# A change to a kernel

A Trainium2 kernel in raw Bass for eight cores. Each change is traced through the code before it is run; then its result is given, and at the end why.

## The inputs

From the reference program:

~~~python
kernel_name = 'mk_macaron_d1_jaxref_1024_885aa4'
def setup_inputs(seed: int = 0):
    np.random.seed(seed)
    _w = jnp.asarray
    def _L0_attn_setup():
        import jax, jax.numpy as jnp
        import numpy as np
        D_MODEL = 1024
        D_STATE = 64
        EPS = 1e-05
        key = jax.random.key(seed)
        ks = jax.random.split(key, 10)
        B, L, M, S = (4, 4096, D_MODEL, D_STATE)
        s = 0.02
        return {'x': jax.random.normal(ks[0], (B, L, M), jnp.float32), 'A_log': jax.random.normal(ks[1], (1, 1, S), jnp.float32), 'Dmat': jax.random.normal(ks[2], (S, M), jnp.float32) * s, 'W_in': jax.random.normal(ks[3], (2 * M, M), jnp.float32) * s, 'b_in': jnp.zeros((2 * M,), jnp.float32), 'W_xp': jax.random.normal(ks[4], (S, M), jnp.float32) * s, 'b_xp': jnp.zeros((S,), jnp.float32), 'W_out': jax.random.normal(ks[5], (M, M), jnp.float32) * s, 'b_out': jnp.zeros((M,), jnp.float32), 'gamma': jnp.ones((M,), jnp.float32), 'beta': jnp.zeros((M,), jnp.float32)}
    _L0_attn_in = _L0_attn_setup()
    def _L0_ffn_setup():
        import jax, jax.numpy as jnp
        import numpy as np
        CAPACITY_FACTOR = 1.0
        def _route(token_inputs, Wg, capacity):
            dt = token_inputs.dtype
            logits = jnp.einsum('bnd,de->bne', token_inputs, Wg)
            gates = jax.nn.softmax(logits, axis=-1)
            expert_idx = jnp.argmax(gates, axis=-1)
            mask = jax.nn.one_hot(expert_idx, Wg.shape[1], dtype=dt)
            gate = jnp.sum(gates * mask, axis=-1)
            pos = jnp.cumsum(mask, axis=1) * mask - mask
            keep = mask * (pos < capacity).astype(dt)
            pos_oh = jax.nn.one_hot(pos.astype(jnp.int32), capacity, dtype=dt)
            dispatch = keep[..., None] * pos_oh
            combine = dispatch * gate[:, :, None, None]
            return (dispatch, combine)
        key = jax.random.key(seed)
        k1, k2, k3, k4 = jax.random.split(key, 4)
        B, N, D, E, H = (8, 2048, 1024, 8, 4096)
        return {'token_inputs': jax.random.normal(k1, (B, N, D), dtype=jnp.float32), 'Wg': jax.random.normal(k2, (D, E), dtype=jnp.float32) * 0.02, 'W1': jax.random.normal(k3, (E, D, H), dtype=jnp.float32) * 0.02, 'W2': jax.random.normal(k4, (E, H, D), dtype=jnp.float32) * 0.02}
    _L0_ffn_in = _L0_ffn_setup()
    _d = {
        "L0_attn_x": _L0_attn_in["x"],
        "L0_attn_A_log": _L0_attn_in["A_log"],
        "L0_attn_Dmat": _L0_attn_in["Dmat"],
        "L0_attn_W_in": _L0_attn_in["W_in"],
        "L0_attn_b_in": _L0_attn_in["b_in"],
        "L0_attn_W_xp": _L0_attn_in["W_xp"],
        "L0_attn_b_xp": _L0_attn_in["b_xp"],
        "L0_attn_W_out": _L0_attn_in["W_out"],
        "L0_attn_b_out": _L0_attn_in["b_out"],
        "L0_attn_gamma": _L0_attn_in["gamma"],
        "L0_attn_beta": _L0_attn_in["beta"],
        "L0_ffn_Wg": _L0_ffn_in["Wg"],
        "L0_ffn_W1": _L0_ffn_in["W1"],
        "L0_ffn_W2": _L0_ffn_in["W2"],
    }
    _x0 = _d["L0_attn_x"]
    _d["L0_attn_x"] = jax.random.normal(jax.random.fold_in(jax.random.key(seed), 1), (1, 16384, 1024), dtype=_x0.dtype)
    del _x0
    return _d
~~~

## The kernel

This version passes the check below. Parts that the changes do not touch are left out, as marked.

~~~python
import numpy as np
from contextlib import ExitStack
import concourse.bass as bass
import concourse.mybir as mybir
from concourse.bass_utils import run_bass_kernel_spmd
from concourse.bass_core_rust import IndirectOffsetOnAxis
F32 = mybir.dt.float32
BF16 = mybir.dt.bfloat16
U32 = mybir.dt.uint32
I32 = mybir.dt.int32
AF = mybir.ActivationFunctionType
ALU = mybir.AluOpType
AX = mybir.AxisListType
N_TOK = 16384
D = 1024
H = 4096
E = 8
CAP = N_TOK // E
NT = N_TOK // 128
NCH = N_TOK // 512
NQ = N_TOK // 512
NCORES = 8
SLICE_OF = (7, 6, 1, 0, 5, 4, 3, 2)
OWN = 28
EPS = 1e-5
# ... lines 26 to 29 left out
MAGIC = float(0x5F3759DF)
NXS = 144
CST = {}
CST_W = 0
# ... lines 34 to 38 left out
def yrow(gq):
    return 128 + (gq % 4) * 4096 + (gq // 4) * 512
def build():
    nc = bass.Bass("TRN2", target_bir_lowering=False, dynamic_dma_scratch_size=8192)
    def din(name, shape, dt=F32):
        return nc.dram_tensor(name, shape, dt, kind="ExternalInput").ap()
    def dram(name, shape, dt):
        return nc.dram_tensor(name, shape, dt).ap()
# ... lines 47 to 62 left out
    out_d = nc.dram_tensor("out", [CAP, D], F32, kind="ExternalOutput").ap()
# ... lines 64 to 71 left out
    with ExitStack() as ctx:
        base = 8448
        KB = 1024
        def at(name, shape, dt, off):
            return nc.alloc_sbuf_tensor_at(name, shape, dt, offset=base + off)
# ... lines 77 to 79 left out
        XGT = [at(f"XGT{i}", [128, 4096], BF16, (160 + 8 * i) * KB) for i in range(2)]
        XG = [at(f"XG{i}", [128, D], F32, (176 + 4 * i) * KB) for i in range(2)]
        XNB = [at(f"XNB{i}", [128, D], BF16, (184 + 2 * i) * KB) for i in range(2)]
        YO = [at(f"YO{i}", [128, D], BF16, (188 + 2 * i) * KB) for i in range(2)]
        XS = at("XS", [128, D], F32, 192 * KB)
        BETB = at("BETB", [128, D], F32, 196 * KB)
        Y1G = [at(f"Y1G{i}", [128, D], BF16, (200 + 2 * i) * KB) for i in range(2)]
        LOG = at("LOG", [128, 1024], F32, 204 * KB)
        pofs = [208 * KB]
        def small(name, w, dt=F32):
            n = w * (2 if dt == BF16 else 4)
            n = (n + 31) // 32 * 32
            t = at(name, [128, w], dt, pofs[0])
            pofs[0] += n
            return t
        CS_ = small("CST", CST_W)
        MX1 = small("MX1", NT)
        KG = small("KG", NT)
        SLOT = small("SLOT", NT, U32)
        SUTB = small("SUTB", 128, BF16)
        ONESB = small("ONESB", 128, BF16)
        IDB = small("IDB", 128, BF16)
        WGCB = small("WGCB", 256, BF16)
        GB = small("GB", 256, BF16)
        IDQ = [small(f"IDQ{i}", 4, U32) for i in range(2)]
        BN = small("BN", 12)
        MV = small("MV", 2)
        CAR = [small(f"CAR{i}", 8) for i in range(2)]
        BINPP = small("BINPP", 16)
        HBIN = small("HBIN", 16)
        AA = small("AA", 1)
        BXPM = small("BXPM", 32)
        BW = small("BW", 8)
        rT = [small(f"rT{i}", 4) for i in range(6)]
        rE = [small(f"rE{i}", 32) for i in range(3)]
        OHB = small("OHB", 32, BF16)
        assert base + pofs[0] <= 229368, base + pofs[0] - 229368
        XT = [at(f"XT{i}", [128, 4096], F32, (64 + 16 * i) * KB) for i in range(4)]
        SQ = at("SQ", [128, 384], F32, 128 * KB)
        WGC32 = at("WGC32", [128, 256], F32, 130 * KB)
        WGT = at("WGT", [128, 64], F32, 131 * KB)
        LGS1 = [at(f"LGS1_{i}", [128, 512], F32, (132 + 2 * i) * KB) for i in range(2)]
        TOKID = at("TOKID", [128, 128], U32, 136 * KB)
        SCI = at("SCI", [128, NT], U32, 137 * KB + 512)
        CSN = at("CSN", [128, 8], F32, 137 * KB)
        MVX = at("MVX", [128, 2 * NT], F32, 200 * KB)
        RSD = at("RSD", [128, NT], F32, 201 * KB)
        rN = [at(f"rN{i}", [128, NT], F32, 201 * KB + 512 * (i + 1)) for i in range(3)]
        WINT = at("WINT", [128, 8 * 2048], BF16, 0)
        WST = [at(f"WST{i}", [128, 2048], F32, (32 + 8 * i) * KB) for i in range(4)]
        WOUTN = at("WOUTN", [128, 8 * 1024], BF16, 32 * KB)
        WOUTT = at("WOUTT", [128, 8 * 1024], BF16, 48 * KB)
        X1 = [at("X1_0", [128, D], F32, 192 * KB), at("X1_1", [128, D], F32, 196 * KB)]
        XP = at("XP", [128, 8 * 512], BF16, 64 * KB)
        ZT = [at(f"ZT{i}", [128, 8 * 512], BF16, (72 + 8 * i) * KB) for i in range(2)]
        YS = at("YS", [128, 8 * 512], BF16, 88 * KB)
        US = [at(f"US{i}", [64, 512], F32, (96 + 2 * i) * KB) for i in range(2)]
        HF = [at(f"HF{i}", [64, 512], F32, (100 + 2 * i) * KB) for i in range(2)]
        HB = at("HB", [64, 512], BF16, 104 * KB)
        WXPT = at("WXPT", [128, 512], BF16, 105 * KB)
        LGS3 = at("LGS3", [128, 512], F32, 106 * KB)
        DMATB = at("DMATB", [64, D], BF16, 108 * KB)
        X1R = [at(f"X1R{i}", [128, D], F32, (110 + 4 * i) * KB) for i in range(2)]
        X2 = [at(f"X2_{i}", [128, D], F32, (118 + 4 * i) * KB) for i in range(2)]
        XN3 = at("XN3", [128, 16 * D], BF16, 128 * KB)
        l4 = 204 * KB
        CSC = at("CSC", [128, NT], F32, l4)
        FW = at("FW", [128, 8], F32, l4 + 512)
        VAR1 = at("VAR1", [128, 4], F32, l4 + 544)
        MUT = at("MUT", [128, 4], F32, l4 + 3968)
        S1 = at("S1", [128, 16], F32, l4 + 576)
        NS2 = at("NS2", [128, 16], F32, l4 + 640)
        RSD3 = at("RSD3", [128, 16], F32, l4 + 704)
        PT2 = at("PT2", [128, 16], F32, l4 + 768)
        KEPT2 = at("KEPT2", [128, 16], F32, l4 + 832)
        MX2 = at("MX2", [128, 16], F32, l4 + 896)
        LOG2 = at("LOG2", [128, 128], F32, l4 + 1024)
        OH2 = at("OH2", [128, 128], F32, l4 + 1536)
        CB = at("CB", [128, 8], F32, l4 + 2048)
# ... lines 159 to 163 left out
        IDXW = at("IDXW", [128, 56], U32, l4 + 3712)
        EXPJ = at("EXPJ", [128, 8], F32, l4 + 3936)
        BOUTB = at("BOUTB", [128, D], F32, 188 * KB)
        H2 = at("H2", [128, 32 * 256], BF16, 128 * KB)
        XR = XNB
# ... lines 169 to 171 left out
        PH = [ctx.enter_context(nc.psum_tensor(f"PH{i}", [128, 512], F32)) for i in range(2)]
        PT = [ctx.enter_context(nc.psum_tensor(f"PT{i}", [128, 512], F32)) for i in range(2)]
        PY = [ctx.enter_context(nc.psum_tensor(f"PY{i}", [128, 1024], F32)) for i in range(2)]
        PU = PY[0][:, 0:512]
        PL = PY[0][:, 512:1024]
        PHD = [PY[1][:, 0:512], PY[1][:, 512:1024]]
        def cst(name):
            a, b = CST[name]
            return CS_[:, a:b]
        def sem(name):
            return ctx.enter_context(nc.semaphore(name))
# ... lines 183 to 200 left out
        s_xn = sem("s_xn")
# ... lines 202 to 230 left out
        s_st1 = sem("s_st1")
# ... lines 232 to 251 left out
        s_xn3 = sem("s_xn3")
# ... lines 253 to 273 left out
        def _(sp):
# ... lines 275 to 282 left out
            sp.dma_start(out=BETB[:], in_=betb_d[:]).then_inc(s_betb, 16)
            sp.wait_ge(s_ids, 16 * NT)
            for g in range(2):
                sp.dma_start(out=IDQ[g][:],
# ... lines 287 to 289 left out
            for g in range(NQ):
                if g + 2 < NQ:
                    sp.wait_ge(s_xn, 4 * (g + 1))
                    sp.dma_start(out=IDQ[g % 2][:],
                                 in_=idt[yrow(g + 2):yrow(g + 2) + 512, :]
                                 .rearrange("(p j) o -> p (j o)", j=4)).then_inc(s_idq[g % 2], 16)
                if g < 24:
                    for _ in range(6):
                        if nxs >= 1:
                            sp.wait_ge(s_xsd, nxs)
                        src = xp_d[nxs * 128:(nxs + 1) * 128, :] if nxs < NT else \
                            win_d[(nxs - NT) * 128:(nxs - NT + 1) * 128, :]
                        sp.dma_start(out=XS[:], in_=src).then_inc(s_xs, 16)
                        nxs += 1
                if g == NQ - 1:
                    for t in range(2):
                        sp.wait_ge(s_xn, NT + t)
                        sp.dma_start(out=XG[t][:], in_=xp_d[t * 128:(t + 1) * 128, :]
                                     ).then_inc(s_x1ld[t], 16)
                    for dc in range(4):
                        sp.wait_ge(s_h, (NQ - 1) * 32 + 4 * (4 + dc + 1))
                        sp.wait_ge(s_c1[4 + dc], 16 * E)
                        sp.dma_start(out=WST[dc][:], in_=wint_d[:, dc * 2048:(dc + 1) * 2048]
# ... lines 313 to 317 left out
                for ps in range(2):
                    n = 2 * g + ps
                    for i in range(2):
                        yq = y1d[yrow(g):yrow(g) + 512, :].rearrange("(p j) d -> j p d", j=4)
                        sp.wait_ge(s_ye[i], n + 1)
                        sp.dma_start(out=yq[2 * ps + i], in_=YO[i][:]).then_inc(s_yst[i], 16)
                    if g == NQ - 1 and ps == 0:
                        for dc in range(4, 8):
# ... lines 326 to 329 left out
            def x_load(i):
                sp.wait_ge(s_x1, i - 1)
                sp.dma_start(out=XG[i % 2][:], in_=xp_d[i * 128:(i + 1) * 128, :]
                             ).then_inc(s_x1ld[i % 2], 16)
            def x1o_store(i):
                o = i - 4 * OWN
                sp.wait_ge(s_x1, i + 1)
                sp.dma_start(out=x1o[o * 128:(o + 1) * 128, :], in_=X1[i % 2][:]
                             ).then_inc(s_x1o[i % 2], 16)
            def x1r_load(o):
                sp.wait_ge(s_x1o[o % 2], 16 * (o // 2 + 1))
                if o >= 2:
                    sp.wait_ge(s_x2, 2 * (o - 2) + 2)
                sp.dma_start(out=X1R[o % 2][:], in_=x1o[o * 128:(o + 1) * 128, :]
                             ).then_inc(s_x1r[o % 2], 16)
            def x2_store(o):
                sp.wait_ge(s_x2, 2 * o + 2)
                sp.dma_start(out=x2o[o * 128:(o + 1) * 128, :], in_=X2[o % 2][:]
                             ).then_inc(s_x2st[o % 2], 16)
# ... lines 349 to 385 left out
            def xr_load(k):
                if k >= 2:
                    sp.wait_ge(s_t5, k - 1)
                sp.dma_start(out=XR[k % 2][:], in_=xg2[k * 128:(k + 1) * 128, :]
                             ).then_inc(s_xr[k % 2], 16)
            def v1_load(j, hb):
                if j == 0:
                    sp.wait_ge(s_p, 16 * NCH)
                    sp.wait_ge(s_yy, 32)
                else:
                    sp.wait_ge(s_h5, (j - 1) * 32 + 4 * (hb + 1))
                sp.dma_start(out=W1[hb][:], in_=w1b[(j * 8 + hb) * 128:(j * 8 + hb + 1) * 128, :]
                             ).then_inc(s_c1[hb], 16)
            def v2_load(j, hb):
                if j == 0:
                    sp.wait_ge(s_xn3, 16)
                    sp.wait_ge(s_rb, NCH)
                    sp.wait_ge(s_x2st[0], 16 * 8)
                    sp.wait_ge(s_x2st[1], 16 * 8)
                elif hb < 7:
                    sp.wait_ge(s_v2f, (j - 1) * 7 + hb + 1)
                else:
                    sp.wait_ge(s_y5, j)
                sp.dma_start(out=W2[hb][:], in_=w2b[(j * 8 + hb) * 128:(j * 8 + hb + 1) * 128, :]
                             ).then_inc(s_c2[hb], 16)
# ... lines 411 to 445 left out
        def _(g):
# ... lines 447 to 453 left out
            g.reg_mov(b_wrow, E * 1024 - 1)
            g.iota(TOKID[:], [[128, NT]], base=0, channel_multiplier=1).then_inc(s_tok, 1)
            g.dma_start(out=y1d[0:128, :], in_=zro_d[:]).then_inc(s_zpad, 16)
            g.dma_start(out=y2d[R2:R2 + 128, :], in_=zro_d[:]).then_inc(s_zpad, 16)
# ... lines 458 to 471 left out
            def gather(k):
                q = k // 4
                g.wait_ge(s_idq[q % 2], 16 * (q // 2 + 1))
                if k >= 2:
                    g.wait_ge(s_xn, k - 1)
                g.indirect_dma_start(out=XG[k % 2][:], out_offset=None, in_=xp_d[:],
                                     in_offset=IndirectOffsetOnAxis(IDQ[q % 2][:, k % 4:k % 4 + 1], 0),
                                     bounds_check=b_pad, oob_is_err=False
                                     ).then_inc(s_xg[k % 2], 16)
# ... lines 481 to 536 left out
            def add_bout(o):
                g.wait_ge(s_x1a, o + 1)
                g.tensor_tensor(X1R[o % 2][:], X1R[o % 2][:], BOUTB[:], ALU.add).then_inc(s_x1s, 1)
# ... lines 540 to 556 left out
            g.wait_ge(s_zx2, 16 * (R2 // 128))
            g.wait_ge(s_xn3, 16)
            for o in range(16):
                g.indirect_dma_start(out=xg2[:],
# ... lines 561 to 592 left out
        def _(t):
# ... lines 594 to 605 left out
            def rank(PX, n_pre):
                for tt in range(n_pre):
                    for u in range(tt + 1):
                        t.matmul(PX[:, tt * 8:tt * 8 + 8], SUTB[:] if u == tt else ONESB[:],
                                 OHB[:, u * 8:u * 8 + 8], start=(u == 0), stop=(u == tt))
                for u in range(4):
                    mm = t.matmul(PX[:, 32:40], ONESB[:], OHB[:, u * 8:u * 8 + 8],
                                  start=(u == 0), stop=(u == 3))
                return mm
# ... lines 615 to 640 left out
            def transpose(k):
                t.wait_ge(s_xn, k + 1)
                if k < NT:
                    pt = PT[k % 2]
                    if k >= 2:
                        t.wait_ge(s_xgt, k - 1)
                    else:
                        t.wait_ge(s_slot, NCH)
                else:
                    pt = PT[0]
                    t.wait_ge(s_xgt, k)
                pb = pt[:].bitcast(BF16)
                for dc in range(8):
                    mm = t.transpose(pb[:, dc * 128:(dc + 1) * 128],
                                     XNB[k % 2][:, dc * 128:(dc + 1) * 128], IDB[:])
                mm.then_inc(s_tp, 1)
            for k in range(4):
                transpose(k)
            for gq in range(NQ):
# ... lines 660 to 675 left out
                for ps in range(2):
# ... lines 677 to 697 left out
                    mm.then_inc(s_y, 1)
            t.wait_ge(s_g, 32 * NQ)
            t.wait_ge(s_win, 8)
            t.wait_ge(s_p3w, 32)
            t.wait_ge(s_ye[0], 64)
            t.wait_ge(s_ye[1], 64)
            def proj(c, ft):
                r = c * 16 + ft
                if r >= 2:
                    t.wait_ge(s_pj, r - 1)
                for dc in range(8):
                    mm = t.matmul(PH[r % 2][:],
                                  WINT[:, dc * 2048 + ft * 128:dc * 2048 + (ft + 1) * 128],
                                  XGT[c % 2][:, dc * 512:(dc + 1) * 512],
                                  start=(dc == 0), stop=(dc == 7))
                mm.then_inc(s_p, 1)
            def umm(c, ft):
                t.wait_ge(s_pj, c * 16 + ft + 1)
                if ft == 0 and c >= 1:
                    t.wait_ge(s_u, c)
                return t.matmul(PU[0:64, :], WXPT[:, ft * 64:(ft + 1) * 64],
                                XP[:, ft * 512:(ft + 1) * 512], start=(ft == 0), stop=(ft == 7))
# ... lines 720 to 733 left out
            for c in range(NCH + 1):
                prev = c - 1
                if c < NCH:
                    t.wait_ge(s_xgt, 4 * (NQ + c + 1))
                for ft in range(8):
                    if c < NCH:
# ... lines 740 to 742 left out
                    if c >= 1:
                        m = prev * 8 + ft
                        if ft == 0:
                            t.wait_ge(s_hb, c)
                            if prev > OWN:
                                t.wait_ge(s_x2, 8 * (prev - OWN))
                        if m >= 2:
                            t.wait_ge(s_ys, m - 1)
# ... lines 751 to 767 left out
                for ft in range(8, 16):
                    if c < NCH:
                        proj(c, ft)
                        if ft == 8:
                            umm(c, 7).then_inc(s_pu, 1)
                        if ft % 2 == 1 and c + 1 < NCH:
                            transpose(4 * (NQ + c + 1) + (ft - 9) // 2)
                        if c == 0 and ft == 10:
                            t.wait_ge(s_won, 16)
                            for mc in range(8):
                                for n in range(8):
                                    mm = t.matmul(PT[1][:, mc * 8:mc * 8 + 8],
                                                  WOUTN[:, n * 1024 + mc * 128:
                                                        n * 1024 + (mc + 1) * 128],
# ... lines 782 to 784 left out
                    if c >= 1:
# ... lines 786 to 796 left out
                        if ft == 15:
                            t.wait_ge(s_oh2, c)
                            rank(PT[1], 4 if prev >= OWN else 0).then_inc(s_px2, 1)
            def transpose5(k):
                t.wait_ge(s_xr[k % 2], 16 * (k // 2 + 1))
                if k >= 2:
                    t.wait_ge(s_xt5, k - 1)
                else:
                    t.wait_ge(s_rb, NCH)
                pb = PT[k % 2][:].bitcast(BF16)
                for dc in range(8):
                    mm = t.transpose(pb[:, dc * 128:(dc + 1) * 128],
                                     XR[k % 2][:, dc * 128:(dc + 1) * 128], IDB[:])
                mm.then_inc(s_t5, 1)
# ... lines 811 to 855 left out
        def _(s):
# ... lines 857 to 860 left out
            for c in range(NCH):
# ... lines 862 to 864 left out
                s.activation(LGS1[c % 2][:], PH[c % 2][:], AF.Copy).then_inc(s_lgs1, 1)
            def xgt_evict(k):
                gq, j = k // 4, k % 4
                s.wait_ge(s_tp, k + 1)
                pb = (PT[k % 2] if k < NT else PT[0])[:].bitcast(BF16)
                s.activation(XGT[gq % 2][:].rearrange("p (c t) -> p c t", t=512)
                             [:, :, j * 128:(j + 1) * 128],
                             pb.rearrange("p (c t) -> p c t", t=128), AF.Copy).then_inc(s_xgt, 1)
# ... lines 873 to 906 left out
            s.wait_ge(s_c2[5], 16 * E)
            def x1s(o):
                s.wait_ge(s_x1r[o % 2], 16 * (o // 2 + 1))
                s.wait_ge(s_st1, OWN + o // 4 + 1)
                s.activation(X1R[o % 2][:], X1R[o % 2][:], AF.Identity, scale=S1[:, o:o + 1],
                             bias=NS2[:, o:o + 1]).then_inc(s_x1a, 1)
            for c in range(NCH + 1):
                prev = c - 1
                ow = 4 * (prev - OWN)
                for ft in range(8):
# ... lines 917 to 926 left out
                for ft in range(8, 16):
                    if c < NCH:
# ... lines 929 to 938 left out
                            s.activation(US[c % 2][:], PU[0:64, :], AF.Identity,
                                         scale=cst("MSK")[0:64, c:c + 1],
                                         bias=BXPM[0:64, c:c + 1]).then_inc(s_u, 1)
                        if ft % 2 == 1 and c + 1 < NCH:
                            xgt_evict(4 * (NQ + c + 1) + (ft - 9) // 2)
                    if c >= 1 and ft == 10:
                        s.wait_ge(s_pl, c)
                        if c >= 2:
# ... lines 947 to 983 left out
        def _(v):
            nd = [0]
            def fin(ins):
                nd[0] += 1
                ins.then_inc(s_dv, 1)
            def fence():
                v.wait_ge(s_dv, nd[0])
            def e3(ap, n=4):
                return ap.rearrange("p (t e) -> p t e", e=8)
            def b_e(ap, n):
                return ap.unsqueeze(2).broadcast_to([128, n, 8])
            def b_t(ap, n):
                return ap.unsqueeze(1).broadcast_to([128, n, 8])
            def rsqrt(out, w, y, a):
                fin(v.tensor_scalar(a.bitcast(I32), w.bitcast(I32), 1, None, ALU.logical_shift_right))
                fence()
                fin(v.tensor_scalar(y.bitcast(I32), a.bitcast(I32), -1.0, MAGIC, ALU.mult, ALU.add))
                for it in range(3):
                    fence()
                    fin(v.tensor_tensor(a, y, y, ALU.mult))
                    fence()
                    fin(v.scalar_tensor_tensor(a, a, -0.5, w, ALU.mult, ALU.mult))
                    fence()
                    fin(v.scalar_tensor_tensor(out if it == 2 else y, a, 1.5, y, ALU.add, ALU.mult))
            v.wait_ge(s_cst, 16)
            v.wait_ge(s_sq, 16)
            fin(v.memset(WGC32[:], 0.0))
# ... lines 1011 to 1031 left out
            v.wait_ge(s_pre, 3)
            v.tensor_copy(BN[:, 0:1], BW[:, 0:1]).then_inc(s_pre, 1)
            ioe = e3(cst("IOE8"))
            def pick(L3, mx, moff):
                v.tensor_reduce(mx, L3, AX.X, ALU.max).then_inc(s_dv, 1)
                nd[0] += 1
                fence()
                fin(v.tensor_tensor(e3(rE[1][:]), L3, b_e(mx, 4), ALU.is_equal))
                fence()
                fin(v.tensor_tensor(e3(rE[1][:]), e3(rE[1][:]), ioe, ALU.mult))
                fence()
                fin(v.tensor_reduce(rT[0][:], e3(rE[1][:]), AX.X, ALU.min))
                fence()
                fin(v.tensor_scalar(rT[0][:], rT[0][:], moff, None, ALU.add))
                fence()
# ... lines 1047 to 1090 left out
            def stats(x):
                fin(v.bn_stats(BN[:, 0:6], x[:, 0:512]))
                fin(v.bn_stats(BN[:, 6:12], x[:, 512:1024]))
                fence()
            def x_tile(k):
                v.wait_ge(s_xg[k % 2], 16 * (k // 2 + 1))
                stats(XG[k % 2])
                fin(v.bn_aggr(MV[:], BN[:]))
                fence()
                fin(v.tensor_scalar(rT[0][:, 0:1], MV[:, 1:2], EPS, None, ALU.add))
                fence()
                rsqrt(rT[3][:, 0:1], rT[0][:, 0:1], rT[1][:, 0:1], rT[2][:, 0:1])
                fence()
                if k >= 2:
                    v.wait_ge(s_tp, k - 1)
                v.tensor_scalar(XNB[k % 2][:], XG[k % 2][:], MV[:, 0:1], rT[3][:, 0:1],
                                ALU.subtract, ALU.mult).then_inc(s_xn, 1)
                v.wait_ge(s_xn, k + 1)
            def c_x1(i):
                v.wait_ge(s_x1ld[i % 2], 16 * (i // 2 + 1))
                v.wait_ge(s_y1g[i % 2], 16 * (i // 2 + 1))
                if i - 2 >= 4 * OWN:
                    v.wait_ge(s_x1o[i % 2], 16 * ((i - 2 - 4 * OWN) // 2 + 1))
                v.scalar_tensor_tensor(X1[i % 2][:], Y1G[i % 2][:], KG[:, i:i + 1], XG[i % 2][:],
                                       ALU.mult, ALU.add).then_inc(s_x1, 1)
            def c_stats(i):
                v.wait_ge(s_x1, i + 1)
                stats(X1[i % 2])
            def c_chain(i):
                j = i % 4
                fin(v.bn_aggr(MV[:], BN[:]))
                fence()
                fin(v.tensor_copy(VAR1[:, j:j + 1], MV[:, 1:2]))
                fin(v.tensor_copy(MUT[:, j:j + 1], MV[:, 0:1]))
                fin(v.tensor_scalar(FW[:, 4 + j:5 + j], MV[:, 1:2], 1.0 + EPS, EPS * EPS,
                                    ALU.mult, ALU.add))
                fence()
                rsqrt(FW[:, j:j + 1], FW[:, 4 + j:5 + j], rT[4][:, 0:1], rT[5][:, 0:1])
                fence()
            def c_norm(i):
                k = NT + i
                v.wait_ge(s_tp, k - 1)
                v.tensor_scalar(XNB[k % 2][:], X1[i % 2][:], MV[:, 0:1], FW[:, i % 4:i % 4 + 1],
                                ALU.subtract, ALU.mult).then_inc(s_xn, 1)
                v.wait_ge(s_xn, k + 1)
            def c_tile(i):
                c_x1(i)
                c_stats(i)
                c_chain(i)
                c_norm(i)
            def c_fin(c):
                fin(v.tensor_scalar(rT[4][:], VAR1[:], EPS, None, ALU.add))
                fence()
                rsqrt(rT[3][:], rT[4][:], rT[5][:], rT[2][:])
                fence()
                fin(v.tensor_tensor(rT[2][:], FW[:, 4:8], FW[:, 0:4], ALU.mult))
                fence()
                last = v.scalar_tensor_tensor(CSC[:, c * 4:c * 4 + 4], rT[3][:], 1.0, rT[2][:],
                                              ALU.add, ALU.mult)
                if c >= OWN:
                    fin(last)
                    o = 4 * (c - OWN)
                    fin(v.tensor_scalar(S1[:, o:o + 4], rT[3][:], 1.0, None, ALU.add))
                    last = v.scalar_tensor_tensor(NS2[:, o:o + 4], MUT[:], -1.0, rT[3][:],
                                                  ALU.mult, ALU.mult)
                last.then_inc(s_st1, 1)
                v.wait_ge(s_st1, c + 1)
                fence()
            for k in range(4):
                x_tile(k)
            nxs = 0
            for gq in range(NQ):
                if gq < 24:
                    for _ in range(6):
                        v.wait_ge(s_xs, 16 * (nxs + 1))
                        if nxs < NT:
                            v.bn_stats(BN[:, 0:6], XS[:, 0:512]).then_inc(s_dv, 1)
                            nd[0] += 1
                            v.bn_stats(BN[:, 6:12], XS[:, 512:1024]).then_inc(s_xsd, 1)
                            fence()
                            v.wait_ge(s_xsd, nxs + 1)
# ... lines 1172 to 1181 left out
                if gq == 24:
# ... lines 1183 to 1191 left out
                    fence()
                    v.tensor_tensor(L8, L8, b_e(RSD[:], NT), ALU.mult).then_inc(s_kgi, 1)
                if gq == 27:
                    v.wait_ge(s_kge, 1)
# ... lines 1196 to 1200 left out
                                           ).then_inc(s_kge, 1)
                    v.wait_ge(s_kge, 2)
                for ps in range(2):
                    for i in range(2):
                        k = 4 * (gq + 1) + 2 * ps + i
                        if k < NT:
                            x_tile(k)
                        else:
                            c_tile(k - NT)
                    n = 2 * gq + ps
                    if gq == NQ - 1:
                        for dc in range(4 * ps, 4 * ps + 4):
                            v.wait_ge(s_wst[dc % 4], 16 * (dc // 4 + 1))
                            if dc == 0:
# ... lines 1215 to 1220 left out
                    if n >= 1:
                        v.wait_ge(s_yst[0], 16 * n)
                    v.tensor_copy(YO[0][:], PY[0][:]).then_inc(s_ye[0], 1)
            c_fin(0)
            v.wait_ge(s_aa, 2)
            v.wait_ge(s_c2[3], 16 * E)
            fin(v.memset(CAR[0][:], 0.0))
            fence()
            def x2_tile(o):
                for sub in range(2):
                    n = 2 * o + sub
                    v.wait_ge(s_yy, n + 1)
                    if sub == 0:
                        v.wait_ge(s_x1s, o + 1)
                        if o >= 2:
                            v.wait_ge(s_x2st[o % 2], 16 * (o // 2))
                        else:
                            v.wait_ge(s_c2[6], 16 * E)
                            v.wait_ge(s_c2[7], 16 * E)
                    v.tensor_tensor(X2[o % 2][:, sub * 512:(sub + 1) * 512], PHD[sub],
                                    X1R[o % 2][:, sub * 512:(sub + 1) * 512], ALU.add
                                    ).then_inc(s_x2, 1)
                v.wait_ge(s_x2, 2 * o + 2)
                stats(X2[o % 2])
                fin(v.bn_aggr(MV[:], BN[:]))
                fence()
                fin(v.tensor_scalar(rT[4][:, 0:1], MV[:, 1:2], EPS, None, ALU.add))
                fence()
                rsqrt(RSD3[:, o:o + 1], rT[4][:, 0:1], rT[5][:, 0:1], rT[2][:, 0:1])
                fence()
                v.tensor_scalar(XN3[:, o * D:(o + 1) * D], X2[o % 2][:], MV[:, 0:1],
                                RSD3[:, o:o + 1], ALU.subtract, ALU.mult).then_inc(s_xn3, 1)
                v.wait_ge(s_xn3, o + 1)
            def route_a(cc):
                own = cc >= OWN
                o = 4 * (cc - OWN)
                v.wait_ge(s_lt, cc + 1)
                pl = PT[1][:, 0:64].rearrange("p (t e) -> p t e", e=16)
                L3 = e3(LOG2[:, o * 8:o * 8 + 32] if own else rE[0][:])
                mx = MX2[:, o:o + 4] if own else rT[1][:]
                fin(v.tensor_tensor(L3, pl[:, :, 0:8], b_e(CSC[:, cc * 4:cc * 4 + 4], 4), ALU.mult))
                fence()
                fin(v.tensor_tensor(L3, L3, pl[:, :, 8:16], ALU.add))
                fence()
                fin(v.tensor_tensor(L3, L3, b_t(BW[:], 4), ALU.add))
                fence()
                pick(L3, mx, cst("MOFF")[:, cc:cc + 1])
                if own:
                    fin(v.tensor_tensor(e3(OH2[:, o * 8:o * 8 + 32]), ioe, b_e(rT[0][:], 4),
                                        ALU.is_equal))
                v.tensor_tensor(e3(OHB[:]), ioe, b_e(rT[0][:], 4), ALU.is_equal).then_inc(s_oh2, 1)
                v.wait_ge(s_oh2, cc + 1)
                fence()
            def route_b(cc):
                own = cc >= OWN
                o = 4 * (cc - OWN)
                v.wait_ge(s_px2, cc + 1)
                if own:
                    if cc == OWN:
                        fin(v.tensor_copy(CB[:], CAR[cc % 2][:]))
                    fin(v.tensor_tensor(e3(rE[2][:]), e3(PT[1][:, 0:32]), b_t(CAR[cc % 2][:], 4),
                                        ALU.add))
                    fence()
                    fin(v.tensor_tensor(rE[2][:], rE[2][:], OH2[:, o * 8:o * 8 + 32], ALU.mult))
                    fence()
                    fin(v.tensor_reduce(PT2[:, o:o + 4], e3(rE[2][:]), AX.X, ALU.add))
                    fence()
                    fin(v.tensor_scalar(KEPT2[:, o:o + 4], PT2[:, o:o + 4], float(CAP), None,
                                        ALU.is_lt))
                v.tensor_tensor(CAR[(cc + 1) % 2][:], CAR[cc % 2][:], PT[1][:, 32:40], ALU.add
                                ).then_inc(s_rb, 1)
                v.wait_ge(s_rb, cc + 1)
                fence()
            for c in range(NCH + 1):
# ... lines 1295 to 1298 left out
                for mc in range(8):
                    if c >= 1:
# ... lines 1301 to 1304 left out
                        if mc == 0 and c >= 2:
                            v.wait_ge(s_pl, c - 1)
                            if prev > OWN:
                                v.wait_ge(s_yy, 8 * (prev - OWN))
                        v.scalar_tensor_tensor(YS[:, mc * 512:(mc + 1) * 512],
                                               ZT[prev % 2][:, mc * 512:(mc + 1) * 512], 1.0,
                                               PHD[m % 2], ALU.add, ALU.mult).then_inc(s_ys, 1)
                    if more:
                        i = nx + mc // 4
                        if mc % 4 == 0:
                            c_x1(i)
                        elif mc % 4 == 1:
                            c_stats(i)
                        elif mc % 4 == 2:
                            c_chain(i)
                        else:
                            c_norm(i)
                if c < NCH:
                    v.wait_ge(s_u, c + 1)
                    init = 0.0 if c == 0 else HF[prev % 2][0:64, 511:512]
                    fin(v.tensor_tensor_scan(HF[c % 2][:], AA[0:64, :].broadcast_to([64, 512]),
                                             US[c % 2][:], init, ALU.mult, ALU.add))
# ... lines 1327 to 1331 left out
                    v.wait_ge(s_pg, 1)
                    v.tensor_copy(GB[:].rearrange("p (c e) -> p c e", e=32)[:, :, 0:8],
                                  e3(PT[1][:, 0:64])).then_inc(s_gb, 1)
                if more:
                    c_tile(nx + 2)
                if own:
                    x2_tile(4 * (prev - OWN))
                if c >= 1:
                    route_a(prev)
                if own:
                    x2_tile(4 * (prev - OWN) + 1)
                if more:
                    c_tile(nx + 3)
                    c_fin(c + 1)
                if own:
                    x2_tile(4 * (prev - OWN) + 2)
                    x2_tile(4 * (prev - OWN) + 3)
                if c >= 1:
                    route_b(prev)
            CF = CAR[NCH % 2]
            fin(v.tensor_scalar(f8[0][:], CB[:], float(CAP), None, ALU.min))
# ... lines 1353 to 1426 left out
def lay_out(inputs):
# ... lines 1428 to 1431 left out
    def chunks(a):
        return np.ascontiguousarray(a.reshape(8, 128, -1).transpose(1, 0, 2).reshape(128, -1))
    cst = np.zeros((128, CST_W), np.float32)
    def put(name, val):
        a, b = CST[name]
        cst[:, a:b] = val
# ... lines 1438 to 1445 left out
    put("IOE8", np.tile(np.arange(8) - 8, 4)[None])
    put("K256", np.tile((np.arange(7) + 1) * 256, 8)[None])
# ... lines 1448 to 1453 left out
    put("ALOG", np.tile(f["L0_attn_A_log"].reshape(64), 2)[:, None])
    put("BXP", np.tile(f["L0_attn_b_xp"].reshape(64), 2)[:, None])
# ... lines 1456 to 1490 left out
def kernel(**inputs):
    nc = build()
    in_maps = lay_out(inputs)
    res = run_bass_kernel_spmd(nc, in_maps, core_ids=list(range(NCORES)))
    out = np.concatenate([np.asarray(res.results[SLICE_OF.index(r)]["out"])
                          for r in range(NCORES)], axis=0)
    return out.reshape(1, N_TOK, D).astype(np.float32)
~~~

## The check

Each version is built for the chip and then run in the instruction-level simulator with its race detector on. The run must end, and the outputs must be finite and agree with the reference within bounds. A version can fail by a data race, a semaphore race, a deadlock, NaN or inf, wrong values, a read of memory that it has not written, or a refusal by the build. The simulator fills memory that was never written with NaN and refuses most reads of bytes that still belong to an earlier tile.

## Change 1, to the kernel above

~~~diff
--- before.py
+++ after.py
@@ -145,8 +145,9 @@
         l4 = 204 * KB
         CSC = at("CSC", [128, NT], F32, l4)
         FW = at("FW", [128, 8], F32, l4 + 512)
-        VAR1 = at("VAR1", [128, 4], F32, l4 + 544)
-        MUT = at("MUT", [128, 4], F32, l4 + 3968)
+        F4 = at("F4", [128, 8], F32, l4 + 544)
+        MVP = at("MVP", [128, 8], F32, l4 + 3968)
+        MVQ = at("MVQ", [128, 4], F32, l4 + 4000)
         S1 = at("S1", [128, 16], F32, l4 + 576)
         NS2 = at("NS2", [128, 16], F32, l4 + 640)
         RSD3 = at("RSD3", [128, 16], F32, l4 + 704)
@@ -303,7 +304,7 @@
                         nxs += 1
                 if g == NQ - 1:
                     for t in range(2):
-                        sp.wait_ge(s_xn, NT + t)
+                        sp.wait_ge(s_xn, NT - 1 + t)
                         sp.dma_start(out=XG[t][:], in_=xp_d[t * 128:(t + 1) * 128, :]
                                      ).then_inc(s_x1ld[t], 16)
                     for dc in range(4):
@@ -770,8 +771,8 @@
                         proj(c, ft)
                         if ft == 8:
                             umm(c, 7).then_inc(s_pu, 1)
-                        if ft % 2 == 1 and c + 1 < NCH:
-                            transpose(4 * (NQ + c + 1) + (ft - 9) // 2)
+                        if ft in (9, 10, 14, 15) and c + 1 < NCH:
+                            transpose(4 * (NQ + c + 1) + (9, 10, 14, 15).index(ft))
                         if c == 0 and ft == 10:
                             t.wait_ge(s_won, 16)
                             for mc in range(8):
@@ -907,7 +908,7 @@
             s.wait_ge(s_c2[5], 16 * E)
             def x1s(o):
                 s.wait_ge(s_x1r[o % 2], 16 * (o // 2 + 1))
-                s.wait_ge(s_st1, OWN + o // 4 + 1)
+                s.wait_ge(s_st1, 2 * OWN + o // 2 + 1)
                 s.activation(X1R[o % 2][:], X1R[o % 2][:], AF.Identity, scale=S1[:, o:o + 1],
                              bias=NS2[:, o:o + 1]).then_inc(s_x1a, 1)
             for c in range(NCH + 1):
@@ -939,8 +940,8 @@
                             s.activation(US[c % 2][:], PU[0:64, :], AF.Identity,
                                          scale=cst("MSK")[0:64, c:c + 1],
                                          bias=BXPM[0:64, c:c + 1]).then_inc(s_u, 1)
-                        if ft % 2 == 1 and c + 1 < NCH:
-                            xgt_evict(4 * (NQ + c + 1) + (ft - 9) // 2)
+                        if ft in (9, 10, 14, 15) and c + 1 < NCH:
+                            xgt_evict(4 * (NQ + c + 1) + (9, 10, 14, 15).index(ft))
                     if c >= 1 and ft == 10:
                         s.wait_ge(s_pl, c)
                         if c >= 2:
@@ -994,17 +995,23 @@
                 return ap.unsqueeze(2).broadcast_to([128, n, 8])
             def b_t(ap, n):
                 return ap.unsqueeze(1).broadcast_to([128, n, 8])
+            def rs_seed(w, y, a):
+                fin(v.tensor_scalar(a.bitcast(I32), w.bitcast(I32), 1, None, ALU.logical_shift_right))
+                fence()
+                fin(v.tensor_scalar(y.bitcast(I32), a.bitcast(I32), -1.0, MAGIC, ALU.mult, ALU.add))
+                fence()
+            def rs_step(out, w, y, a):
+                fin(v.tensor_tensor(a, y, y, ALU.mult))
+                fence()
+                fin(v.scalar_tensor_tensor(a, a, -0.5, w, ALU.mult, ALU.mult))
+                fence()
+                fin(v.scalar_tensor_tensor(out, a, 1.5, y, ALU.add, ALU.mult))
+                fence()
             def rsqrt(out, w, y, a):
-                fin(v.tensor_scalar(a.bitcast(I32), w.bitcast(I32), 1, None, ALU.logical_shift_right))
-                fence()
-                fin(v.tensor_scalar(y.bitcast(I32), a.bitcast(I32), -1.0, MAGIC, ALU.mult, ALU.add))
-                for it in range(3):
-                    fence()
-                    fin(v.tensor_tensor(a, y, y, ALU.mult))
-                    fence()
-                    fin(v.scalar_tensor_tensor(a, a, -0.5, w, ALU.mult, ALU.mult))
-                    fence()
-                    fin(v.scalar_tensor_tensor(out if it == 2 else y, a, 1.5, y, ALU.add, ALU.mult))
+                rs_seed(w, y, a)
+                rs_step(y, w, y, a)
+                rs_step(y, w, y, a)
+                rs_step(out, w, y, a)
             v.wait_ge(s_cst, 16)
             v.wait_ge(s_sq, 16)
             fin(v.memset(WGC32[:], 0.0))
@@ -1116,46 +1123,61 @@
             def c_stats(i):
                 v.wait_ge(s_x1, i + 1)
                 stats(X1[i % 2])
-            def c_chain(i):
+            def ts(ap):
+                return ap.rearrange("p (t s) -> p t s", s=2)
+            def c_aggr(i):
                 j = i % 4
-                fin(v.bn_aggr(MV[:], BN[:]))
-                fence()
-                fin(v.tensor_copy(VAR1[:, j:j + 1], MV[:, 1:2]))
-                fin(v.tensor_copy(MUT[:, j:j + 1], MV[:, 0:1]))
-                fin(v.tensor_scalar(FW[:, 4 + j:5 + j], MV[:, 1:2], 1.0 + EPS, EPS * EPS,
+                fin(v.bn_aggr(MVP[:, 2 * j:2 * j + 2], BN[:]))
+                fence()
+            def c_seed(i):
+                j = 2 * (i % 4)
+                var = ts(MVP[:, j:j + 4])[:, :, 1]
+                fin(v.tensor_scalar(ts(FW[:, j:j + 4])[:, :, 0], var, 1.0 + EPS, EPS * EPS,
                                     ALU.mult, ALU.add))
-                fence()
-                rsqrt(FW[:, j:j + 1], FW[:, 4 + j:5 + j], rT[4][:, 0:1], rT[5][:, 0:1])
+                fin(v.tensor_scalar(ts(FW[:, j:j + 4])[:, :, 1], var, EPS, None, ALU.add))
+                fence()
+                rs_seed(FW[:, j:j + 4], rT[4][:], rT[5][:])
+                rs_step(rT[4][:], FW[:, j:j + 4], rT[4][:], rT[5][:])
+            def c_root(i):
+                j = 2 * (i % 4)
+                rs_step(rT[4][:], FW[:, j:j + 4], rT[4][:], rT[5][:])
+                rs_step(F4[:, j:j + 4], FW[:, j:j + 4], rT[4][:], rT[5][:])
+            def c_scales(i):
+                j = 2 * (i % 4)
+                f1 = ts(F4[:, j:j + 4])[:, :, 0]
+                f2 = ts(F4[:, j:j + 4])[:, :, 1]
+                fin(v.tensor_tensor(rT[2][:, 0:2], ts(FW[:, j:j + 4])[:, :, 0], f1, ALU.mult))
+                fence()
+                last = v.scalar_tensor_tensor(CSC[:, i:i + 2], f2, 1.0, rT[2][:, 0:2],
+                                              ALU.add, ALU.mult)
+                if i >= 4 * OWN:
+                    fin(last)
+                    o = i - 4 * OWN
+                    fin(v.tensor_scalar(S1[:, o:o + 2], f2, 1.0, None, ALU.add))
+                    last = v.scalar_tensor_tensor(NS2[:, o:o + 2], ts(MVP[:, j:j + 4])[:, :, 0],
+                                                  -1.0, f2, ALU.mult, ALU.mult)
+                last.then_inc(s_st1, 1)
+                v.wait_ge(s_st1, i // 2 + 1)
                 fence()
             def c_norm(i):
                 k = NT + i
+                j = 2 * (i % 4)
                 v.wait_ge(s_tp, k - 1)
-                v.tensor_scalar(XNB[k % 2][:], X1[i % 2][:], MV[:, 0:1], FW[:, i % 4:i % 4 + 1],
+                v.tensor_scalar(XNB[k % 2][:], X1[i % 2][:], MVP[:, j:j + 1], F4[:, j:j + 1],
                                 ALU.subtract, ALU.mult).then_inc(s_xn, 1)
                 v.wait_ge(s_xn, k + 1)
-            def c_tile(i):
+            def c_pair(i):
                 c_x1(i)
+                c_x1(i + 1)
                 c_stats(i)
-                c_chain(i)
+                c_aggr(i)
+                c_stats(i + 1)
+                c_aggr(i + 1)
+                c_seed(i)
+                c_root(i)
+                c_scales(i)
                 c_norm(i)
-            def c_fin(c):
-                fin(v.tensor_scalar(rT[4][:], VAR1[:], EPS, None, ALU.add))
-                fence()
-                rsqrt(rT[3][:], rT[4][:], rT[5][:], rT[2][:])
-                fence()
-                fin(v.tensor_tensor(rT[2][:], FW[:, 4:8], FW[:, 0:4], ALU.mult))
-                fence()
-                last = v.scalar_tensor_tensor(CSC[:, c * 4:c * 4 + 4], rT[3][:], 1.0, rT[2][:],
-                                              ALU.add, ALU.mult)
-                if c >= OWN:
-                    fin(last)
-                    o = 4 * (c - OWN)
-                    fin(v.tensor_scalar(S1[:, o:o + 4], rT[3][:], 1.0, None, ALU.add))
-                    last = v.scalar_tensor_tensor(NS2[:, o:o + 4], MUT[:], -1.0, rT[3][:],
-                                                  ALU.mult, ALU.mult)
-                last.then_inc(s_st1, 1)
-                v.wait_ge(s_st1, c + 1)
-                fence()
+                c_norm(i + 1)
             for k in range(4):
                 x_tile(k)
             nxs = 0
@@ -1201,12 +1223,12 @@
                                            ).then_inc(s_kge, 1)
                     v.wait_ge(s_kge, 2)
                 for ps in range(2):
-                    for i in range(2):
-                        k = 4 * (gq + 1) + 2 * ps + i
-                        if k < NT:
-                            x_tile(k)
-                        else:
-                            c_tile(k - NT)
+                    k = 4 * (gq + 1) + 2 * ps
+                    if k < NT:
+                        x_tile(k)
+                        x_tile(k + 1)
+                    else:
+                        c_pair(k - NT)
                     n = 2 * gq + ps
                     if gq == NQ - 1:
                         for dc in range(4 * ps, 4 * ps + 4):
@@ -1221,7 +1243,6 @@
                     if n >= 1:
                         v.wait_ge(s_yst[0], 16 * n)
                     v.tensor_copy(YO[0][:], PY[0][:]).then_inc(s_ye[0], 1)
-            c_fin(0)
             v.wait_ge(s_aa, 2)
             v.wait_ge(s_c2[3], 16 * E)
             fin(v.memset(CAR[0][:], 0.0))
@@ -1242,15 +1263,19 @@
                                     ).then_inc(s_x2, 1)
                 v.wait_ge(s_x2, 2 * o + 2)
                 stats(X2[o % 2])
-                fin(v.bn_aggr(MV[:], BN[:]))
-                fence()
-                fin(v.tensor_scalar(rT[4][:, 0:1], MV[:, 1:2], EPS, None, ALU.add))
-                fence()
-                rsqrt(RSD3[:, o:o + 1], rT[4][:, 0:1], rT[5][:, 0:1], rT[2][:, 0:1])
-                fence()
-                v.tensor_scalar(XN3[:, o * D:(o + 1) * D], X2[o % 2][:], MV[:, 0:1],
-                                RSD3[:, o:o + 1], ALU.subtract, ALU.mult).then_inc(s_xn3, 1)
-                v.wait_ge(s_xn3, o + 1)
+                fin(v.bn_aggr(MVQ[:, 2 * (o % 2):2 * (o % 2) + 2], BN[:]))
+                fence()
+            def x2_pair(o):
+                x2_tile(o)
+                x2_tile(o + 1)
+                fin(v.tensor_scalar(rT[4][:, 0:2], ts(MVQ[:])[:, :, 1], EPS, None, ALU.add))
+                fence()
+                rsqrt(RSD3[:, o:o + 2], rT[4][:, 0:2], rT[5][:, 0:2], rT[2][:, 0:2])
+                for t in range(2):
+                    v.tensor_scalar(XN3[:, (o + t) * D:(o + t + 1) * D], X2[t][:],
+                                    MVQ[:, 2 * t:2 * t + 1], RSD3[:, o + t:o + t + 1],
+                                    ALU.subtract, ALU.mult).then_inc(s_xn3, 1)
+                v.wait_ge(s_xn3, o + 2)
             def route_a(cc):
                 own = cc >= OWN
                 o = 4 * (cc - OWN)
@@ -1310,15 +1335,22 @@
                                                ZT[prev % 2][:, mc * 512:(mc + 1) * 512], 1.0,
                                                PHD[m % 2], ALU.add, ALU.mult).then_inc(s_ys, 1)
                     if more:
-                        i = nx + mc // 4
-                        if mc % 4 == 0:
-                            c_x1(i)
-                        elif mc % 4 == 1:
-                            c_stats(i)
-                        elif mc % 4 == 2:
-                            c_chain(i)
+                        if mc < 2:
+                            c_x1(nx + mc)
+                        elif mc < 4:
+                            c_stats(nx + mc - 2)
+                            c_aggr(nx + mc - 2)
+                        elif mc == 4:
+                            c_seed(nx)
+                        elif mc == 5:
+                            c_root(nx)
+                        elif mc == 6:
+                            c_scales(nx)
+                            c_norm(nx)
                         else:
-                            c_norm(i)
+                            c_norm(nx + 1)
+                if more:
+                    c_pair(nx + 2)
                 if c < NCH:
                     v.wait_ge(s_u, c + 1)
                     init = 0.0 if c == 0 else HF[prev % 2][0:64, 511:512]
@@ -1332,20 +1364,12 @@
                     v.wait_ge(s_pg, 1)
                     v.tensor_copy(GB[:].rearrange("p (c e) -> p c e", e=32)[:, :, 0:8],
                                   e3(PT[1][:, 0:64])).then_inc(s_gb, 1)
-                if more:
-                    c_tile(nx + 2)
                 if own:
-                    x2_tile(4 * (prev - OWN))
+                    x2_pair(4 * (prev - OWN))
                 if c >= 1:
                     route_a(prev)
                 if own:
-                    x2_tile(4 * (prev - OWN) + 1)
-                if more:
-                    c_tile(nx + 3)
-                    c_fin(c + 1)
-                if own:
-                    x2_tile(4 * (prev - OWN) + 2)
-                    x2_tile(4 * (prev - OWN) + 3)
+                    x2_pair(4 * (prev - OWN) + 2)
                 if c >= 1:
                     route_b(prev)
             CF = CAR[NCH % 2]
~~~

### Trace

1. The hunks in order.
 - Tiles: VAR1 and MUT go. F4 (l4+544, 32 B), MVP (l4+3968, 32 B) and MVQ (l4+4000, 16 B) come.
 - SP: the XG[t] reload waits `s_xn` NT-1+t, not NT+t.
 - Tensor and Scalar: `transpose` and `xgt_evict` move from ft 9, 11, 13, 15 to 9, 10, 14, 15.
 - Scalar `x1s`: the `s_st1` target becomes 2*OWN+o//2+1.
 - Vector `rsqrt`: split into `rs_seed` and `rs_step`, each ending in a fence.
 - Vector: `c_chain` and `c_fin` become `c_aggr`, `c_seed`, `c_root`, `c_scales`; `c_tile` becomes `c_pair`.
 - Vector: the NQ loop calls `c_pair`; `c_fin(0)` goes; `x2_pair` arrives.
 - Vector main loop: the mc stages change, and `c_pair(nx+2)` stands before the scan.

2. Bytes. FW ends at l4+544, F4 runs 544 to 576, and S1 starts at 576. EXPJ ends at 3936+32=3968, MVP runs to 4000, MVQ to 4016. The small area starts at l4+4096. Lines 159 to 163 are left out, so a tile there on 3984 to 4016 cannot be excluded; the printed offsets show none. LOG covers the whole 4 KB. CSC is now written inside gq=31, not after the loop. The last printed LOG work is at gq 24 to 27, and Vector waits `s_kge` 2 there. FW was already written at gq=31, so the region is dead by then.

3. XG reload. Can SP overwrite XG early? XG[0]'s last expert tile is k=126, whose normalisation lifts `s_xn` to 127 = NT-1. XG[1] is last read by k=127, count 128 = NT. The new targets 127 and 128 match exactly. The old target 129 for t=1 would need `c_norm(0)`, which now follows `c_x1(1)`; the edit removes that cycle.

4. Newton chain. `c_seed` fills FW[:, j:j+4] as (v·(1+eps)+eps², v+eps) per tile and fences. `rs_seed` and one step go into rT[4]; `c_root` takes two more steps, the last into F4: three in all, as before. Between mc 4 and mc 5 only the YS instruction runs, which does not touch rT. rT tiles are four wide. In `rs_step(y, w, y, a)` the in-place write is elementwise. Every dependent pair is fenced, which matters because the Trainium skill's VectorE page says the drain does not make a same-engine read-after-write safe.

5. Values. For i%4=1, j=2: `c_norm` reads MVP[:, 2] (mean) and F4[:, 2], the first root of tile 1. For i%4=3, j=6, the same in the second half. `c_scales` gets even i only, so j is 0 or 4. CSC = (f2+1)·(w1·f1), S1 = f2+1, NS2 = -mean·f2: the old formulas. All operands are [128,2], some with step 2, in SBUF at partition 0.

6. Statistics buffers. `c_aggr(i)` fences before `c_stats(i+1)` rewrites BN. X1 has two slots, and the pair has opposite parity. Does `c_x1(i+1)` destroy a live X1? Its slot last held i-1, whose `c_norm` ended with a wait on `s_xn`, and for owned tiles `s_x1o` covers the store.

7. `s_st1`. One increment per pair, so pair i gives i//2+1. For o=0, i=112, the count is 57 = 2*28+1; for o=15, i=126, it is 64 = 56+7+1. NS2 carries the increment after S1 on the same engine, as the old code had it. No other printed wait uses `s_st1`.

8. Can the earlier `c_pair(nx+2)` deadlock with Tensor? `c_norm(nx+3)` waits `s_tp` NT+nx+2, so transpose NT+nx+1 must be done. That is now at ft 10. It waits `s_xgt` NT+nx+1, the eviction of NT+nx, which Scalar does at ft 9. Within the ft 10 iteration the transpose stands ahead of the `if c >= 1` part. Scalar's ft 10 eviction likewise precedes its `s_pl` wait. The exact `s_yy` placement is left out.

9. Scan after the pair. The scan needs `s_u` c+1, given by Scalar from umm(c,7) at Tensor's ft 8. Its product HB is needed at ft 0 of the next trip. The latter does not stand before the transposes at ft 9 and 10. At c=0 the W_out work follows the ft 10 transpose, and GB still follows the scan area. No cycle there.

10. Route order. `route_a` now follows two X2 tiles rather than one. Formerly Tensor had to reach `s_lt` with one tile consumed; now two are. `rank` waits `s_oh2` at ft 15 after the transposes, which lie in PT[0] while `rank` uses PT[1]. The transposes at 14 and 15 need only `c_norm(nx+2)` and `c_norm(nx+3)`, done before the X2 work.

11. The mc stages. At c=0, nx taken as 4 (its line is left out): `c_norm(4)` waits `s_tp` NT+3, given in gq=31. At a middle trip, `c_norm(nx+1)` waits for the previous trip's ft 15 transpose, issued before its `rank`; Vector has already passed `route_b`, which waits on that `rank`. On the last trip `more` is presumably false and no transpose is issued.

12. SP and GpSimd order. `c_x1(nx+3)` now precedes the first two X2 tiles of the trip. Does its load sit behind a wait on those? `x_load(nx+3)` itself waits `s_x1` nx+2, met by `c_x1(nx+1)`. The order among `x_load`, `x1r_load`, `x2_store`, `y1_gather` and `add_bout` is in left-out lines, so a hidden cycle remains possible, without printed evidence.

13. `x2_pair`. Tiles o and o+1 use X2[0] and X2[1], MVQ columns 0-1 and 2-3. XN3 reads X2[t] with o even, so t matches. `x2_tile(o+2)` rewrites X2[0] only after `s_xn3` o+2 and the store wait. X1R for o and o+1 waits on X2 tiles of the previous pair, already added. The final `s_xn3` is 16, as its consumers expect.

14. Weighing: no fault follows from the printed lines. The riskiest new access is `c_x1(nx+3)` with `c_norm(nx+3)` ahead of the X2 work; the ft 10 transpose and the ft 9 eviction close its printed part. The remaining doubt is a deadlock through the unseen SP or GpSimd order. The forecast is a pass.

Verdict before the run: it passes the check (chance of passing: 80 in 100).

### Result

The version passed the check. It also gave the right result on a Trainium2 chip.

## Why change 1 passed

A near version deadlocked:

~~~text
DeadlockException: Deadlock detected!
simulate(): machine quiescent with 5 timeline(s) still parked — deadlock:
  Core 0: SP waits for DVE, DVE waits for SP.
  Core 0: SP is stuck at I-853 (EventSemaphore, just before kernel.py:308): s_xn (Sem123) is 128 and must be >= 129. DVE I-51225 (TensorScalarPtr, kernel.py:1166) would add 1, but comes 46 instructions after I-51179, where DVE is stuck; 127 more instructions would add to it.
  Core 0: DVE is stuck at I-51179 (EventSemaphore, just before kernel.py:1121): s_x1ld1 (Sem182) is 0 and must be >= 16. SP I-854 (DMACopy, kernel.py:308) would add 16, but comes 1 instruction after I-853, where SP is stuck; 63 more instructions would add to it.
[cut]
~~~

From that version to this one:

~~~diff
--- before.py
+++ after.py
@@ -305,5 +305,5 @@
                 if g == NQ - 1:
                     for t in range(2):
-                        sp.wait_ge(s_xn, NT + t)
+                        sp.wait_ge(s_xn, NT - 1 + t)
                         sp.dma_start(out=XG[t][:], in_=xp_d[t * 128:(t + 1) * 128, :]
                                      ).then_inc(s_x1ld[t], 16)
@@ -1365,8 +1365,9 @@
                     v.tensor_copy(GB[:].rearrange("p (c e) -> p c e", e=32)[:, :, 0:8],
                                   e3(PT[1][:, 0:64])).then_inc(s_gb, 1)
+                if own:
+                    x2_pair(4 * (prev - OWN))
                 if c >= 1:
                     route_a(prev)
                 if own:
-                    x2_pair(4 * (prev - OWN))
                     x2_pair(4 * (prev - OWN) + 2)
                 if c >= 1:
~~~

The place most likely to break was the reload of `XG[t]` at `g == NQ - 1`. Vector's `c_pair` now issues `c_x1(i)` and `c_x1(i + 1)` before either `c_norm`, so `c_x1(1)` waits for `s_x1ld[1]` while `s_xn` stands at 128.

The near version kept `sp.wait_ge(s_xn, NT + t)`. For t=1 that asks for 129, whose increment comes from `c_norm(0)`, behind the stuck wait. The message shows this: SP at I-853 with `s_xn` 128 of 129, DVE at I-51179 with `s_x1ld1` 0 of 16, and DVE I-51225, which would add the one, 46 instructions later.

The passing line, `sp.wait_ge(s_xn, NT - 1 + t)`, asks for 127 and 128. Tile 126 is the last expert reader of `XG[0]` and tile 127 of `XG[1]`; their `x_tile` increments give exactly those counts, so each load is released without overwriting a live tile. The old kernel could ask for 129 because `c_tile(0)` finished its `c_norm` before `c_x1(1)`.

The rule comes from the code and the message: a wait must not need an increment that its own waiter's signal holds back. The near version also placed the first `x2_pair` after `route_a`; its run stopped before that part, so the effect of that order is not run.

The trace in hindsight. Step 3 decided it: it recounted 127 and 128 and named the cycle through 129 that the near version's message shows. Step 7 is false in "No other printed wait uses `s_st1`": Vector itself has `v.wait_ge(s_st1, i // 2 + 1)` in `c_scales`. The count agrees with step 7's own formula, so nothing changes. Step 10 says too much with "need only": `transpose(k)` also has `t.wait_ge(s_xgt, k)`, so the transposes at ft 14 and 15 also wait for Scalar's evictions at ft 10 and 14, and the latter follows Scalar's `s_pl` wait. Steps 2, 8, 11 and 12 leaned on left-out lines: tiles near l4+3984, the place of the `s_yy` work, `nx` and `more`, and the SP and GpSimd order. The passing run settles their doubts for the simulator, and the right result on the chip speaks for that run.

To carry over. When two tiles' loads are consumed before either tile's closing increment, recount each load's wait against the last reader of its buffer and check that the increment it needs does not lie behind the load's own consumer.
